# A change to a kernel

A Trainium2 kernel in Tile. Each change is traced through the code before it is run; then its result is given, and at the end why.

## The reference

~~~python
import numpy as np
import jax
import jax.numpy as jnp
def _softmax(x, axis=-1):
    return jax.nn.softmax(x, axis=axis)
def _gelu(x):
    return jax.nn.gelu(x, approximate=True)
def _silu(x):
    return jax.nn.silu(x)
def _sigmoid(x):
    return jax.nn.sigmoid(x)
def _layernorm(x, axis=-1, eps=1e-5):
    m = jnp.mean(x, axis=axis, keepdims=True)
    v = jnp.var(x, axis=axis, keepdims=True)
    return (x - m) / jnp.sqrt(v + eps)
def _scatter_add(tgt, idx, src, axis=0):
    return tgt.at[idx].add(src)
def _segment_sum(src, seg, n):
    return jax.ops.segment_sum(src, seg, n)
kernel_name = 'mk_adj_resnorm_d1_adj_512_30ed13'
def setup_inputs(seed: int = 0):
    np.random.seed(seed)
    _w = jnp.asarray
    def _rec_inputs():
        import jax
        import jax.numpy as jnp
        _gk = jax.random.key(seed)
        x = -0.0002928 + 1 * jax.random.normal(jax.random.fold_in(_gk, 1), (4096, 512), jnp.float32)
        _w = (1.0 + jnp.arange(4096, dtype=jnp.float32)) ** -0.5
        _w = _w / _w.mean()
        _pij = jnp.clip(0.00390625 * _w[:, None] * _w[None, :], 0.0, 1.0)
        _a = jax.random.uniform(jax.random.fold_in(_gk, 2), (4096, 4096)) < _pij
        _a = jnp.logical_or(_a, jnp.eye(4096, dtype=bool))
        _af = _a.astype(jnp.float32)
        _af = _af * jax.random.uniform(jax.random.fold_in(_gk, 3), (4096, 4096), jnp.float32, 0.05, 1e+09)
        adj = _af
        return x, adj
    x, adj = _rec_inputs()
    def _L0_gnn_setup():
        import jax, jax.numpy as jnp
        import numpy as np
        N_HEADS = 4
        N_HIDDEN = 512
        SLOPE = 0.01
        NEG = -1000000000.0
        key = jax.random.key(seed)
        k1, k2, k3, k4 = jax.random.split(key, 4)
        N, F_IN = (8192, 512)
        h = jax.random.normal(k1, (N, F_IN), dtype=jnp.float32)
        W = jax.random.normal(k2, (F_IN, N_HIDDEN * N_HEADS), dtype=jnp.float32) * 0.05
        a = jax.random.normal(k3, (N_HEADS, 2 * N_HIDDEN, 1), dtype=jnp.float32) * 0.05
        adj_mat = jnp.where(jax.random.uniform(k4, (N, N)) < 0.01, 0.0, NEG).astype(jnp.float32)
        return {'h': h, 'adj_mat': adj_mat, 'W': W, 'a': a}
    _L0_gnn_all = _L0_gnn_setup()
    _L0_gnn_in = {k: v for k, v in _L0_gnn_all.items() if k in ('W', 'a', )}
    del _L0_gnn_all
    return {
        "x": x,
        "adj": adj,
        "L0_gnn_W": _L0_gnn_in["W"],
        "L0_gnn_a": _L0_gnn_in["a"],
    }
def reference(x, adj, L0_gnn_W, L0_gnn_a):
    import jax
    import jax.numpy as jnp
    def _L0_gnn_ref(h, adj_mat, W, a):
        import jax, jax.numpy as jnp
        import numpy as np
        N_HEADS = 4
        N_HIDDEN = 512
        SLOPE = 0.01
        NEG = -1000000000.0
        N = h.shape[0]
        ht = (h @ W).reshape(N, N_HEADS, N_HIDDEN).transpose(1, 0, 2)
        a_src = a[:, :N_HIDDEN, 0]
        a_dst = a[:, N_HIDDEN:, 0]
        src = jnp.einsum('hnd,hd->hn', ht, a_src)
        dst = jnp.einsum('hnd,hd->hn', ht, a_dst)
        e = jax.nn.leaky_relu(src[:, :, None] + dst[:, None, :], SLOPE) + adj_mat[None]
        att = jax.nn.softmax(e, axis=-1)
        h_prime = jnp.einsum('hij,hjd->hid', att, ht)
        return h_prime.mean(axis=0)
    x = _layernorm(x + _L0_gnn_ref(x, adj, L0_gnn_W, L0_gnn_a), axis=-1)
    return x
~~~

## The kernel

This version passes the check below.

~~~python
from contextlib import ExitStack
import concourse.bass as bass
import concourse.tile as tile
from concourse import mybir
from concourse.bass import ds, ts
from concourse.masks import make_identity
from concourse._compat import with_exitstack
F32 = mybir.dt.float32
U32 = mybir.dt.uint32
I32 = mybir.dt.int32
AF = mybir.ActivationFunctionType
OP = mybir.AluOpType
AX = mybir.AxisListType
SLOPE = 0.01
EPS = 1e-5
LOWEST = -3.4028234663852886e38
HINTED = tuple(getattr(mybir.EngineType, name) for name in ("PE", "Activation", "DVE", "Pool"))
P = 128
C = 512
E = 32
E_EARLY = 16
E_LAST = 64
EARLY = 18
LAST = 4
@with_exitstack
def gat_resnorm_kernel(
    ctx: ExitStack,
    tc: tile.TileContext,
    x: bass.AP,
    adj: bass.AP,
    W: bass.AP,
    a: bass.AP,
    out: bass.AP,
):
    nc = tc.nc
    N, D = x.shape
    H = a.shape[0]
    KB = D // P
    NB = N // P
    ctx.enter_context(tc.manual_schedule())
    keep = ctx.enter_context(tc.tile_pool(name="keep", bufs=1))
    ident = keep.tile([P, P], F32, name="ident")
    v = keep.tile([P, KB, 2 * H], F32, name="v")
    n_bad = keep.tile([1, NB], I32, name="n_bad")
    any_bad = keep.tile([1, 1], I32, name="any_bad")
    leading_rows(tc, x, adj, W, a, out, ident, v, n_bad, any_bad)
    flag = nc.values_load(any_bad[0:1, 0:1], min_val=0, max_val=N)
    with tc.If(flag > 0, preferred_fallthrough_block=True, label="general"):
        general(tc, x, adj, W, out, ident, v, n_bad)
@with_exitstack
def leading_rows(ctx, tc, x, adj, W, a, out, ident, v, n_bad, any_bad):
    nc = tc.nc
    N, D = x.shape
    H = a.shape[0]
    KB, NB = D // P, N // P
    AHEAD = 5
    Q = 4
    PIECES = 4
    LATE = NB - Q
    BEHIND = LATE - Q
    once = ctx.enter_context(tc.tile_pool(name="once", bufs=1))
    adj_pool = ctx.enter_context(tc.tile_pool(name="adj_pool", bufs=AHEAD + 1))
    y_pool = ctx.enter_context(tc.tile_pool(name="y_pool", bufs=4))
    lead_pool = ctx.enter_context(tc.tile_pool(name="lead_pool", bufs=1))
    LEADS = (8, 8, LAST)
    small = ctx.enter_context(tc.tile_pool(name="small", bufs=5))
    rows = ctx.enter_context(tc.tile_pool(name="rows", bufs=2))
    psum = ctx.enter_context(tc.tile_pool(name="psum", bufs=4, space=bass.MemoryType.PSUM))
    adj_rows = adj.rearrange("(p nb) m -> nb p m", nb=NB)
    spans = ((E_EARLY, 0, EARLY), (E, EARLY, NB - LAST), (E_LAST, NB - LAST, NB))
    adj_segs = {e: adj.rearrange("n (s e) -> (n s) e", e=e) for e, _, _ in spans}
    x_rows = x.rearrange("(p nb) d -> p nb d", nb=NB)
    out_rows = out.rearrange("(p nb) d -> p nb d", nb=NB)
    w_blocks = W.rearrange("(p kb) (h d) -> p (kb h) d", p=P, h=H)
    once.tile([P, 24], F32, name="pad")
    hold = once.tile([P, NB, D], F32, name="hold")
    w_at = NB - KB * H
    w_sum = once.tile([P, KB, D], F32, name="w_sum")
    a_rows = once.tile([2 * H, D], F32, name="a_rows")
    once.tile([P, 32], F32, name="pad_end")
    adj_t = {}
    def pieces(ib):
        return PIECES if ib == NB - 1 else 2 if ib >= LATE else 1
    def load_adj(ib):
        if 0 <= ib < NB:
            t = adj_t[ib] = adj_pool.tile([P, N], F32, name="adj_t")
            n = pieces(ib)
            for k in range(n):
                nc.sync.dma_start(t[:, ts(k, N // n)], adj_rows[ib][:, ts(k, N // n)])
    def load_x(lo, n):
        nc.sync.dma_start(hold[:, ds(lo, n), :], x_rows[:, ds(lo, n), :])
    def load_w(kb, n):
        nc.sync.dma_start(hold[:, ds(w_at + kb * H, n * H), :], w_blocks[:, ds(kb * H, n * H), :])
    load_adj(0)
    for s in range(2):
        for h in range(0, H, H // 2):
            nc.scalar.dma_start(
                a_rows[ds(s * H + h, H // 2), :], a[ds(h, H // 2), ts(s, D), :].rearrange("h d o -> h (d o)")
            )
    for kb in range(0, KB, 2):
        load_w(kb, 2)
        load_adj(kb // 2 + 1)
    for ib in range(KB // 2 + 1, AHEAD):
        load_adj(ib)
    load_x(0, Q)
    make_identity(nc, ident)
    first = once.tile([P, NB], U32, name="first")
    for e, lo, hi in spans:
        nc.gpsimd.iota(
            first[:, lo:hi], pattern=[[N // e, hi - lo]], base=lo * N // e, channel_multiplier=NB * N // e
        )
    ones = once.tile([P, P], F32, name="ones")
    nc.gpsimd.memset(ones, 1.0)
    width = once.tile([P, len(spans)], U32, name="width")
    for k, (e, _, _) in enumerate(spans):
        nc.gpsimd.iota(width[:, k : k + 1], pattern=[[0, 1]], base=e, channel_multiplier=0)
    power = once.tile([P, 3], F32, name="power")
    nc.gpsimd.memset(power, -0.5)
    eps = once.tile([P, 1], F32, name="eps")
    nc.gpsimd.memset(eps, EPS)
    top = once.tile([P, NB, 8], F32, name="top")
    inner = once.tile([P, NB, 8], F32, name="inner")
    xx = once.tile([P, NB], F32, name="xx")
    nm = once.tile([P, NB], F32, name="nm")
    sd = once.tile([P, NB], F32, name="sd")
    lead_by = once.tile([P, 1], F32, name="lead_by")
    def span_of(ib):
        return next(k for k, (_, lo, hi) in enumerate(spans) if lo <= ib < hi)
    seg_of, at_of, lead_of, y_t, yt_of, o_ps = {}, {}, {}, {}, {}, {}
    def segment_maxima(ib, lo, hi):
        e = spans[span_of(ib)][0]
        if lo == 0:
            seg_of[ib] = small.tile([P, N // e], F32, name=f"seg{e}", bufs=2)
        n = max(pieces(ib), 2)
        for k in range(lo * n // PIECES, hi * n // PIECES):
            nc.vector.tensor_reduce(
                seg_of[ib][:, ts(k, N // e // n)],
                adj_t[ib][:, ts(k, N // n)].rearrange("p (s e) -> p s e", e=e), axis=AX.X, op=OP.max,
            )
    def find_segment(ib):
        seg = seg_of.pop(ib)
        nc.vector.max(out=top[:, ib, :], in_=seg)
        at = at_of[ib] = small.tile([P, 8], U32, name="at")
        nc.vector.max_index(at, top[:, ib, :], seg)
        if ib < NB - 1:
            fetch_segment(ib)
    def fetch_segment(ib):
        at = at_of.pop(ib)
        row = small.tile([P, 1], U32, name="row")
        nc.gpsimd.tensor_tensor(row, at[:, 0:1], first[:, ib : ib + 1], op=OP.add)
        k = span_of(ib)
        e = spans[k][0]
        lead = lead_pool.tile([P, e], F32, name=f"lead{e}", bufs=LEADS[k])
        nc.gpsimd.indirect_dma_start(
            out=lead, out_offset=None, in_=adj_segs[e],
            in_offset=bass.IndirectOffsetOnAxis(ap=row[:, :1], axis=0),
        )
        lead_of[ib] = lead
        if ib < NB - 1:
            start = at_of[ib] = small.tile([P, 1], U32, name="start")
            nc.gpsimd.tensor_tensor(start, at[:, 0:1], width[:, k : k + 1], op=OP.mult)
    def gather_rows(ib, col):
        y = y_t[ib] = y_pool.tile([P, D], F32, name="y")
        nc.gpsimd.indirect_dma_start(
            out=y, out_offset=None, in_=x,
            in_offset=bass.IndirectOffsetOnAxis(ap=col[:, :1], axis=0),
        )
    def find_inner(ib):
        nc.vector.max(out=inner[:, ib, :], in_=lead_of[ib])
    def find_column(ib):
        if ib < BEHIND:
            find_inner(ib)
        within = small.tile([P, 8], U32, name="within")
        nc.vector.max_index(within, top[:, ib, :], lead_of[ib])
        col = small.tile([P, 1], U32, name="col")
        nc.gpsimd.tensor_tensor(col, at_of.pop(ib), within[:, 0:1], op=OP.add)
        gather_rows(ib, col)
    def find_column_in_row(ib):
        col = small.tile([P, 8], U32, name="col")
        nc.vector.max_index(col, top[:, ib, :], adj_t[ib])
        gather_rows(ib, col)
    def turn(ib):
        y = y_t.pop(ib)
        tp = psum.tile([P, KB, P], F32, name="tp", bufs=2)
        for kb in range(KB):
            nc.tensor.transpose(tp[:, kb, :], y[:, ds(kb, P, KB)], ident)
        yt = yt_of[ib] = rows.tile([P, KB, P], F32, name="yt")
        nc.scalar.copy(yt, tp)
    def residual(ib):
        start = ib not in o_ps
        if start:
            o_ps[ib] = psum.tile([P, D], F32, name="o")
        nc.tensor.matmul(o_ps[ib], ident, hold[:, ib, :], start=start, stop=False)
    def products(ib, lo=0, hi=KB):
        start = ib not in o_ps
        if start:
            o_ps[ib] = psum.tile([P, D], F32, name="o")
        for kb in range(lo, hi):
            nc.tensor.matmul(
                o_ps[ib], yt_of[ib][:, kb, :], w_sum[:, kb, :],
                start=(start and kb == 0), stop=(kb == KB - 1),
            )
    def row_norm(ib):
        sq = rows.tile([P, D], F32, name="sq")
        nc.scalar.activation(sq, hold[:, ib, :], AF.Square, accum_out=xx[:, ib : ib + 1])
    def put_by(ib):
        if ib == BEHIND:
            o_ps["by"] = adj_pool.tile([P, N // D, D], F32, name="adj_t")
        nc.scalar.copy(o_ps["by"][:, ib - BEHIND, :], o_ps.pop(ib))
    def add_x(engine, ib):
        o = o_ps[ib] = o_ps["by"][:, ib - BEHIND, :]
        engine.tensor_add(o, o, hold[:, ib, :])
    def stats(ib):
        o, i = o_ps[ib], slice(ib, ib + 1)
        sq = rows.tile([P, D], F32, name="sq")
        nc.scalar.activation(sq, o, AF.Identity, scale=-1.0 / D, accum_out=nm[:, i])
        sq = rows.tile([P, D], F32, name="sq")
        nc.scalar.activation(sq, o, AF.Square, bias=nm[:, i], accum_out=sd[:, i])
    def rstd(i):
        nc.gpsimd.tensor_scalar(sd[:, i], sd[:, i], 1.0 / D, EPS, op0=OP.mult, op1=OP.add)
        nc.gpsimd.tensor_tensor(sd[:, i], sd[:, i], power[:, : i.stop - i.start], op=OP.pow)
        nc.gpsimd.tensor_mul(nm[:, i], nm[:, i], sd[:, i])
    def finish(ib):
        i = slice(ib, ib + 1)
        nc.scalar.activation(hold[:, ib, :], o_ps.pop(ib), AF.Identity, bias=nm[:, i], scale=sd[:, i])
    def residual_in_halves(ib):
        o_ps[ib] = [psum.tile([P, D // 2], F32, name="o") for _ in range(2)]
        for k, o in enumerate(o_ps[ib]):
            nc.tensor.matmul(o, ident, hold[:, ib, ts(k, D // 2)], start=True, stop=False)
    def products_of_half(ib, k):
        for kb in range(KB):
            nc.tensor.matmul(
                o_ps[ib][k], yt_of[ib][:, kb, :], w_sum[:, kb, ts(k, D // 2)],
                start=False, stop=(kb == KB - 1),
            )
    mean_var, rt = {}, {}
    def moments(ib):
        if ib < NB - 1:
            st = small.tile([P, nc.vector.BN_STATS_DIM], F32, name="st", bufs=2)
            nc.vector.bn_stats(st, o_ps[ib])
        else:
            st = halves_st
        mv = mean_var[ib] = small.tile([P, nc.vector.BN_AGGR_DIM], F32, name="mv", bufs=3)
        nc.vector.bn_aggr(mv, st)
        r = rt[ib] = sd[:, ib : ib + 1]
        nc.scalar.activation(r, mv[:, 1:2], AF.Sqrt, bias=eps)
    def factor(ib, shift=False):
        nc.vector.reciprocal(rt[ib], rt[ib])
        if shift:
            nc.vector.scalar_tensor_tensor(
                nm[:, ib : ib + 1], mean_var[ib][:, 0:1], -1.0, rt[ib], op0=OP.mult, op1=OP.mult
            )
    def normalise(ib, o, columns=slice(0, D)):
        nc.vector.tensor_scalar(
            hold[:, ib, columns], o, mean_var[ib][:, 0:1], rt[ib], op0=OP.subtract, op1=OP.mult
        )
    halves_st = once.tile([P, 2, nc.vector.BN_STATS_DIM], F32, name="halves_st")
    def stats_of_half(ib, k):
        nc.vector.bn_stats(halves_st[:, k, :], o_ps[ib][k])
    def finish_in_halves(ib):
        halves, i = o_ps.pop(ib), slice(ib, ib + 1)
        normalise(ib, halves[0], slice(0, D // 2))
        nc.scalar.activation(hold[:, ib, D // 2 :], halves[1], AF.Identity, bias=nm[:, i], scale=sd[:, i])
    def store(queue, lo, n):
        queue.dma_start(out_rows[:, ds(lo, n), :], hold[:, ds(lo, n), :])
    def mean_of_heads(kb):
        o = psum.tile([P, D], F32, name="o")
        for h in range(H):
            nc.tensor.matmul(o, ident, hold[:, w_at + kb * H + h, :], start=(h == 0), stop=(h == H - 1))
        nc.scalar.activation(w_sum[:, kb, :], o, AF.Copy, scale=1.0 / H)
    at_d = once.tile([P, KB, 2 * H], F32, name="at_d")
    vn = once.tile([P, 1], F32, name="vn")
    pv = psum.tile([P, KB, 2 * H], F32, name="pv", bufs=1)
    def turn_a():
        tp = psum.tile([P, KB, P], F32, name="tp", bufs=2)
        for k in range(KB):
            nc.tensor.transpose(tp[:, k, : 2 * H], a_rows[:, ts(k, P)], ident[: 2 * H, : 2 * H])
        nc.scalar.copy(at_d, tp[:, :, : 2 * H])
    def turn_w(kb, h):
        tp = psum.tile([P, KB, P], F32, name="tp", bufs=2)
        for k in range(KB):
            nc.tensor.transpose(tp[:, k, :], hold[:, w_at + kb * H + h, ts(k, P)], ident)
        wt = rows.tile([P, KB, P], F32, name="wt")
        nc.scalar.copy(wt, tp)
        return wt
    def head_vector(kb, h, wt):
        for k in range(KB):
            nc.tensor.matmul(
                pv[:, kb, h : 2 * H : H], wt[:, k, :], at_d[:, k, h : 2 * H : H],
                start=(k == 0), stop=(k == KB - 1),
            )
    def head_norms():
        nc.vector.tensor_copy(v, pv)
        vv = once.tile([P, KB, 2 * H], F32, name="vv")
        nc.vector.tensor_mul(vv, v, v)
        pn = psum.tile([P, KB, 2 * H], F32, name="px", bufs=1)
        nc.tensor.matmul(pn, ones, vv, start=True, stop=True)
        n2 = once.tile([P, 2 * H], F32, name="n2")
        nc.vector.tensor_reduce(n2, pn.rearrange("p k c -> p c k"), axis=AX.X, op=OP.add)
        nc.scalar.activation(n2, n2, AF.Sqrt)
        both = once.tile([P, H], F32, name="both")
        nc.vector.tensor_add(both, n2[:, :H], n2[:, H:])
        nc.vector.tensor_reduce(vn, both, axis=AX.X, op=OP.max)
    xg = once.tile([1, 1], F32, name="xg")
    of_bound = {}
    def bound(part):
        if part == 0:
            xm = once.tile([P, 1], F32, name="xm")
            nc.vector.tensor_reduce(xm, xx, axis=AX.X, op=OP.max)
            px = of_bound[0] = psum.tile([1, P], F32, name="px", bufs=1)
            nc.tensor.transpose(px, xm, ident)
        elif part == 1:
            nc.vector.tensor_reduce(xg, of_bound[0], axis=AX.X, op=OP.max)
        elif part == 2:
            pb = of_bound[2] = psum.tile([P, 1], F32, name="px", bufs=1)
            nc.tensor.matmul(pb, ones[0:1, :], xg, start=True, stop=True)
        else:
            nc.vector.tensor_mul(lead_by, of_bound[2], vn)
            nc.vector.tensor_scalar(lead_by, lead_by, 1.05, 110.0, op0=OP.mult, op1=OP.add)
    gap = once.tile([P, NB], F32, name="gap")
    def test():
        a1 = top[:, :, 0]
        nc.vector.tensor_tensor(gap, top[:, :, 1], inner[:, :, 1], op=OP.max)
        size = once.tile([P, NB], F32, name="size")
        nc.vector.scalar_tensor_tensor(size, a1, -1.0, a1, op0=OP.mult, op1=OP.max)
        nc.vector.tensor_sub(gap, a1, gap)
        nc.vector.tensor_scalar(size, size, -(2.0 ** -22), lead_by, op0=OP.mult, op1=OP.subtract)
        nc.vector.scalar_tensor_tensor(gap, gap, 0.9999, size, op0=OP.mult, op1=OP.add)
        nc.vector.tensor_scalar(gap, gap, 0.0, None, op0=OP.is_gt)
    def count():
        pg = psum.tile([1, NB], F32, name="px", bufs=1)
        nc.tensor.matmul(pg, ones[:, 0:1], gap, start=True, stop=True)
        return pg
    def report(pg):
        nc.vector.tensor_scalar(n_bad, pg, -1.0, float(P), op0=OP.mult, op1=OP.add)
        total = once.tile([1, 1], F32, name="total")
        nc.vector.tensor_reduce(total, pg, axis=AX.X, op=OP.add)
        nc.vector.tensor_scalar(any_bad, total, -1.0, float(N), op0=OP.mult, op1=OP.add)
    x_at = {Q - 1: (Q, 2 * Q), 3 * Q - 1: (3 * Q, Q), 4 * Q - 1: (4 * Q, 2 * Q)}
    vectors = [(kb, h) for kb in range(KB) for h in range(H)]
    vectors_at = {t: 2 if t < 3 else 1 for t in range(1, 15)}
    COLUMN, PROJECT, STATS, FINISH = 2, 3, 4, 6
    for t in range(NB):
        if t == NB // 2:
            tc.mark_branch_hint_location("general", engines=HINTED)
        if t in x_at:
            load_x(*x_at[t])
        if t + AHEAD == NB - 1:
            load_x(LATE, Q)
        load_adj(t + AHEAD)
        middle = 1 if t == NB - 1 else 2
        segment_maxima(t, 0, middle)
        if t >= COLUMN:
            find_column(t - COLUMN)
        segment_maxima(t, middle, PIECES)
        pair = FINISH <= t < BEHIND + FINISH and t % 2 == 0
        if pair:
            rstd(slice(t - FINISH, t - FINISH + 2))
        if t == NB - 1:
            for ib in (BEHIND, BEHIND + 2):
                load_x(ib, 2)
        find_segment(t)
        if t < 2:
            mean_of_heads(t)
        elif t == 2:
            mean_of_heads(2)
            mean_of_heads(3)
        if t == 0:
            turn_a()
        turned = [(*vectors[0], turn_w(*vectors.pop(0))) for _ in range(vectors_at.get(t, 0))]
        if t == 16:
            head_norms()
        ib = t - PROJECT
        if t == NB - 1:
            for late in range(LATE, NB):
                row_norm(late)
        if t == NB - 2:
            residual(LATE)
            residual(LATE + 1)
        if ib >= 0:
            turn(ib)
            if ib > BEHIND:
                products(ib - 1, KB - 1, KB)
            if ib < BEHIND:
                residual(ib)
        for some in turned:
            head_vector(*some)
        if ib >= 0:
            products(ib, 0, KB if ib < BEHIND else KB - 1)
        if t >= BEHIND + STATS:
            put_by(t - STATS)
        elif t >= STATS:
            stats(t - STATS)
            row_norm(t - STATS)
        if pair:
            finish(t - FINISH)
            finish(t - FINISH + 1)
    for ib in range(BEHIND, LATE):
        row_norm(ib)
    nc.scalar.activation(xx, xx, AF.Sqrt)
    for ib in range(0, 2 * Q, Q):
        store(nc.sync, ib, Q)
    for ib in range(2 * Q, 4 * Q, 2):
        store(nc.sync, ib, 2)
    for ib in range(4 * Q, BEHIND, Q):
        store(nc.sync, ib, Q)
    add_x(nc.gpsimd, BEHIND)
    find_column(NB - 2)
    fetch_segment(NB - 1)
    add_x(nc.gpsimd, BEHIND + 1)
    find_column_in_row(NB - 1)
    add_x(nc.gpsimd, BEHIND + 2)
    products(LATE, KB - 1, KB)
    turn(NB - 3)
    residual_in_halves(NB - 1)
    products(NB - 3, 0, 1)
    stats(BEHIND)
    bound(0)
    moments(LATE)
    bound(1)
    products(NB - 3, 1, KB - 1)
    bound(2)
    stats(BEHIND + 1)
    factor(LATE)
    normalise(LATE, o_ps.pop(LATE))
    for ib in range(BEHIND, NB):
        find_inner(ib)
    bound(3)
    test()
    turn(NB - 2)
    stats(BEHIND + 2)
    rstd(slice(BEHIND, BEHIND + 3))
    products(NB - 3, KB - 1, KB)
    pg = count()
    products(NB - 2, 0, KB - 1)
    report(pg)
    moments(NB - 3)
    factor(NB - 3)
    normalise(NB - 3, o_ps.pop(NB - 3))
    turn(NB - 1)
    products(NB - 2, KB - 1, KB)
    add_x(nc.vector, LATE - 1)
    finish(BEHIND)
    finish(BEHIND + 1)
    moments(LATE - 1)
    finish(BEHIND + 2)
    products_of_half(NB - 1, 0)
    products_of_half(NB - 1, 1)
    nc.vector.tensor_add(hold[:, NB - 2, :], o_ps[NB - 2], hold[:, NB - 2, :])
    o_ps[NB - 2] = hold[:, NB - 2, :]
    moments(NB - 2)
    factor(LATE - 1, shift=True)
    finish(LATE - 1)
    stats_of_half(NB - 1, 0)
    factor(NB - 2)
    normalise(NB - 2, o_ps.pop(NB - 2))
    stats_of_half(NB - 1, 1)
    moments(NB - 1)
    factor(NB - 1, shift=True)
    finish_in_halves(NB - 1)
    for ib, n in ((LATE, 2), (BEHIND, 2), (BEHIND + 2, 2), (NB - 2, 1)):
        store(nc.sync, ib, n)
    store(nc.sync, NB - 1, 1)
@with_exitstack
def general(ctx, tc, x, adj, W, out, ident, v, n_bad):
    nc = tc.nc
    N, D = x.shape
    KB, NB, NCH, Q = D // P, N // P, N // C, C // P
    H = v.shape[2] // 2
    const = ctx.enter_context(tc.tile_pool(name="const", bufs=1))
    x_sb = const.tile([P, NB, D], F32, name="x_sb")
    dst_b = const.tile([P, H, N], F32, name="dst_b")
    src = const.tile([P, NB, H], F32, name="src")
    w_sb = const.tile([P, KB, H * D], F32, name="w_sb")
    x_blocks = x.rearrange("(nb p) d -> p nb d", p=P)
    w_blocks = W.rearrange("(kb p) m -> p kb m", p=P)
    with ExitStack() as pre:
        sd_all = pre.enter_context(tc.tile_pool(name="all", bufs=1)).tile([2 * H, N], F32, name="sd_all")
        two = pre.enter_context(tc.tile_pool(name="two", bufs=2))
        pps = pre.enter_context(tc.tile_pool(name="pps", bufs=2, space=bass.MemoryType.PSUM))
        for g in range(NCH):
            nc.gpsimd.dma_start(x_sb[:, ts(g, Q), :], x_blocks[:, ts(g, Q), :])
        for kb in range(KB):
            nc.gpsimd.dma_start(w_sb[:, kb, :], w_blocks[:, kb, :])
        for g in range(NCH):
            xT = two.tile([P, KB, C], F32, name="xT")
            for q in range(Q):
                ps = pps.tile([P, KB, P], F32, name="ps_x")
                for kb in range(KB):
                    nc.tensor.transpose(ps[:, kb, :], x_sb[:, g * Q + q, ds(kb, P, KB)], ident)
                nc.scalar.copy(xT[:, :, ts(q, P)], ps)
            ps = pps.tile([2 * H, C], F32, name="ps_sd")
            for kb in range(KB):
                nc.tensor.matmul(ps, v[:, kb, :], xT[:, kb, :], start=(kb == 0), stop=(kb == KB - 1))
            sd = sd_all[:, ts(g, C)]
            nc.vector.tensor_copy(sd, ps)
            for h in range(H):
                pb = pps.tile([P, C], F32, name="ps_b")
                one_hot = ident[: 2 * H, H + h : H + h + 1].to_broadcast([2 * H, P])
                nc.tensor.matmul(pb, one_hot, sd, start=True, stop=True)
                nc.vector.tensor_copy(dst_b[:, h, ts(g, C)], pb)
        for g in range(NCH):
            pt = pps.tile([P, Q, 2 * H], F32, name="ps_s")
            for q in range(Q):
                rows_of = sd_all[:, ds(g * Q + q, P, NB)]
                nc.tensor.transpose(pt[:, q, :], rows_of, ident[: 2 * H, : 2 * H])
            nc.vector.tensor_copy(src[:, ts(g, Q), :], pt[:, :, :H])
    score = ctx.enter_context(tc.tile_pool(name="score", bufs=1))
    turned = ctx.enter_context(tc.tile_pool(name="turned", bufs=2))
    stat = ctx.enter_context(tc.tile_pool(name="stat", bufs=2))
    psum = ctx.enter_context(tc.tile_pool(name="psum_g", bufs=2, space=bass.MemoryType.PSUM))
    def block(ib):
        src_i = stat.tile([P, H], F32, name="src_i", bufs=1)
        nc.vector.tensor_copy(src_i, src[:, ds(ib, 1), :].rearrange("p o h -> p (o h)"))
        held = psum.tile([P, D], F32, name="o_ps", bufs=1)
        adj_t = score.tile([P, N], F32, name="adj_g")
        nc.gpsimd.dma_start(adj_t, adj[ds(ib, P, NB), :])
        for h in range(H):
            s = score.tile([P, N], F32, name="s")
            nc.scalar.activation(s, dst_b[:, h, :], AF.Identity, bias=src_i[:, h : h + 1])
            nc.vector.scalar_tensor_tensor(s, s, SLOPE, s, op0=OP.mult, op1=OP.max)
            m = stat.tile([P, 1], F32, name="m")
            nc.vector.tensor_tensor_reduce(
                out=s, in0=s, in1=adj_t, scale=1.0, scalar=LOWEST, op0=OP.add, op1=OP.max, accum_out=m
            )
            nc.vector.tensor_scalar_mul(m, m, -1.0)
            z = stat.tile([P, 1], F32, name="z")
            nc.scalar.activation(s, s, AF.Exp, bias=m, accum_out=z)
            y_ps = psum.tile([P, D], F32, name="y_ps")
            for c in range(NCH):
                ps = psum.tile([P, Q, P], F32, name="pt_ps")
                for q in range(Q):
                    nc.tensor.transpose(ps[:, q, :], s[:, ds(c * C + q * P, P)], ident)
                pt = turned.tile([P, Q, P], F32, name="pt")
                (nc.scalar.copy if c % 2 else nc.vector.tensor_copy)(pt, ps)
                for q in range(Q):
                    nc.tensor.matmul(
                        y_ps, pt[:, q, :], x_sb[:, c * Q + q, :],
                        start=(c == 0 and q == 0), stop=(c == NCH - 1 and q == Q - 1),
                    )
            nc.vector.tensor_scalar_mul(z, z, float(H))
            nc.vector.reciprocal(z, z)
            y = turned.tile([P, D], F32, name="y_g")
            nc.vector.tensor_scalar_mul(y, y_ps, z)
            ps = psum.tile([P, Q, P], F32, name="pt_ps")
            for q in range(Q):
                nc.tensor.transpose(ps[:, q, :], y[:, ts(q, P)], ident)
            yt = turned.tile([P, KB, P], F32, name="pt")
            nc.scalar.copy(yt, ps)
            for kb in range(KB):
                nc.tensor.matmul(
                    held, yt[:, kb, :], w_sb[:, kb, ts(h, D)],
                    start=(h == 0 and kb == 0), stop=(h == H - 1 and kb == KB - 1),
                )
        r = turned.tile([P, D], F32, name="y_g")
        nc.gpsimd.dma_start(r, x[ds(ib, P, NB), :])
        nc.vector.tensor_add(r, r, held)
        st = stat.tile([P, nc.vector.BN_STATS_DIM], F32, name="st_g")
        nc.vector.bn_stats(st, r)
        mv = stat.tile([P, nc.vector.BN_AGGR_DIM], F32, name="mv_g")
        nc.vector.bn_aggr(mv, st)
        sd = stat.tile([P, 1], F32, name="sd_g")
        nc.vector.tensor_scalar_add(sd, mv[:, 1:2], EPS)
        nc.scalar.activation(sd, sd, AF.Sqrt)
        nc.vector.reciprocal(sd, sd)
        nc.vector.tensor_scalar(r, r, mv[:, 0:1], sd, op0=OP.subtract, op1=OP.mult)
        nc.gpsimd.dma_start(out[ds(ib, P, NB), :], r)
    with tc.For_i(0, NB, 1) as ib:
        of_block = stat.tile([1, 1], I32, name="of_block", bufs=1)
        nc.vector.tensor_copy(of_block, n_bad[0:1, ds(ib, 1)])
        here = nc.values_load(of_block[0:1, 0:1], min_val=0, max_val=P)
        with tc.If(here > 0):
            block(ib)
_INS = ['x', 'adj', 'L0_gnn_W', 'L0_gnn_a']
_OUTS = [((4096, 512), 'float32')]
def kernel(**inputs):
    import numpy as _np
    import concourse.bacc as _bacc
    import concourse.tile as _tile
    from concourse import mybir as _mybir
    from concourse.bass_utils import run_bass_kernel_spmd as _run
    nc = _bacc.Bacc("TRN2", target_bir_lowering=False, num_devices=1)
    arrays, args = {}, []
    for name in _INS:
        a = _np.ascontiguousarray(inputs[name])
        arrays[f"in_{name}_dram"] = a
        args.append(nc.dram_tensor(f"in_{name}_dram", a.shape, _mybir.dt.from_np(a.dtype), kind="ExternalInput").ap())
    for i, (shape, dtype) in enumerate(_OUTS):
        dt = _mybir.dt.from_np(_np.dtype(dtype))
        args.append(nc.dram_tensor(f"out_{i}_dram", shape, dt, kind="ExternalOutput").ap())
    with _tile.TileContext(nc) as tc:
        gat_resnorm_kernel(tc, *args)
    r = _run(nc, [arrays], core_ids=[0])
    got = tuple(r.results[0][f"out_{i}_dram"] for i in range(len(_OUTS)))
    return got[0]
~~~

## The check

Each version is built for the chip and then run in the instruction-level simulator with its race detector on. The run must end, and the outputs must be finite and agree with the reference within bounds. A version can fail by a data race, a semaphore race, a deadlock, NaN or inf, wrong values, a read of memory that it has not written, or a refusal by the build. The simulator fills memory that was never written with NaN and refuses most reads of bytes that still belong to an earlier tile. Tile gives a tile its slot at its first write; tiles of one tag take their slots in the order in which the code first writes them, while other ready work may be reordered; a deadlock over slots is found when the kernel is built.

## Change 1, to the kernel above

~~~diff
--- before.py
+++ after.py
@@ -58,8 +58,9 @@
     PIECES = 4
     LATE = NB - Q
     BEHIND = LATE - Q
+    SLOTS = AHEAD + 1
+    PAIRED = range(4, 18)
     once = ctx.enter_context(tc.tile_pool(name="once", bufs=1))
-    adj_pool = ctx.enter_context(tc.tile_pool(name="adj_pool", bufs=AHEAD + 1))
     y_pool = ctx.enter_context(tc.tile_pool(name="y_pool", bufs=4))
     lead_pool = ctx.enter_context(tc.tile_pool(name="lead_pool", bufs=1))
     LEADS = (8, 8, LAST)
@@ -68,11 +69,13 @@
     psum = ctx.enter_context(tc.tile_pool(name="psum", bufs=4, space=bass.MemoryType.PSUM))
     adj_rows = adj.rearrange("(p nb) m -> nb p m", nb=NB)
     spans = ((E_EARLY, 0, EARLY), (E, EARLY, NB - LAST), (E_LAST, NB - LAST, NB))
+    adj_pairs = adj.rearrange("(p nb) m -> p nb m", nb=NB)
     adj_segs = {e: adj.rearrange("n (s e) -> (n s) e", e=e) for e, _, _ in spans}
     x_rows = x.rearrange("(p nb) d -> p nb d", nb=NB)
     out_rows = out.rearrange("(p nb) d -> p nb d", nb=NB)
     w_blocks = W.rearrange("(p kb) (h d) -> p (kb h) d", p=P, h=H)
     once.tile([P, 24], F32, name="pad")
+    ring = once.tile([P, SLOTS, N], F32, name="adj_t")
     hold = once.tile([P, NB, D], F32, name="hold")
     w_at = NB - KB * H
     w_sum = once.tile([P, KB, D], F32, name="w_sum")
@@ -81,9 +84,14 @@
     adj_t = {}
     def pieces(ib):
         return PIECES if ib == NB - 1 else 2 if ib >= LATE else 1
+    def load_pair(ib):
+        slot = ib % SLOTS
+        for k in range(2):
+            adj_t[ib + k] = ring[:, slot + k, :]
+        nc.sync.dma_start(ring[:, ds(slot, 2), :], adj_pairs[:, ds(ib, 2), :])
     def load_adj(ib):
         if 0 <= ib < NB:
-            t = adj_t[ib] = adj_pool.tile([P, N], F32, name="adj_t")
+            t = adj_t[ib] = ring[:, ib % SLOTS, :]
             n = pieces(ib)
             for k in range(n):
                 nc.sync.dma_start(t[:, ts(k, N // n)], adj_rows[ib][:, ts(k, N // n)])
@@ -92,16 +100,14 @@
     def load_w(kb, n):
         nc.sync.dma_start(hold[:, ds(w_at + kb * H, n * H), :], w_blocks[:, ds(kb * H, n * H), :])
     load_adj(0)
-    for s in range(2):
-        for h in range(0, H, H // 2):
-            nc.scalar.dma_start(
-                a_rows[ds(s * H + h, H // 2), :], a[ds(h, H // 2), ts(s, D), :].rearrange("h d o -> h (d o)")
-            )
+    for s, h, n in ((0, 0, H), (1, 0, H // 2), (1, H // 2, H // 2)):
+        nc.scalar.dma_start(a_rows[ds(s * H + h, n), :], a[ds(h, n), ts(s, D), :].rearrange("h d o -> h (d o)"))
     for kb in range(0, KB, 2):
         load_w(kb, 2)
         load_adj(kb // 2 + 1)
-    for ib in range(KB // 2 + 1, AHEAD):
+    for ib in range(KB // 2 + 1, PAIRED[0]):
         load_adj(ib)
+    load_pair(PAIRED[0])
     load_x(0, Q)
     make_identity(nc, ident)
     first = once.tile([P, NB], U32, name="first")
@@ -205,7 +211,7 @@
         nc.scalar.activation(sq, hold[:, ib, :], AF.Square, accum_out=xx[:, ib : ib + 1])
     def put_by(ib):
         if ib == BEHIND:
-            o_ps["by"] = adj_pool.tile([P, N // D, D], F32, name="adj_t")
+            o_ps["by"] = ring[:, (ib + 2) % SLOTS, :].rearrange("p (b d) -> p b d", d=D)
         nc.scalar.copy(o_ps["by"][:, ib - BEHIND, :], o_ps.pop(ib))
     def add_x(engine, ib):
         o = o_ps[ib] = o_ps["by"][:, ib - BEHIND, :]
@@ -340,22 +346,33 @@
     vectors = [(kb, h) for kb in range(KB) for h in range(H)]
     vectors_at = {t: 2 if t < 3 else 1 for t in range(1, 15)}
     COLUMN, PROJECT, STATS, FINISH = 2, 3, 4, 6
+    SLACK = range(5, PAIRED[-1] + 4)
     for t in range(NB):
+        steps = [t - 1] if t in SLACK else [t]
+        if t == SLACK[0]:
+            steps = []
+        elif t == SLACK[-1] + 1:
+            steps = [t - 1, t]
         if t == NB // 2:
             tc.mark_branch_hint_location("general", engines=HINTED)
         if t in x_at:
             load_x(*x_at[t])
         if t + AHEAD == NB - 1:
             load_x(LATE, Q)
-        load_adj(t + AHEAD)
+        if t + AHEAD in PAIRED[2:]:
+            if t % 2 == 0:
+                load_pair(t + AHEAD - 1)
+        else:
+            load_adj(t + AHEAD)
         middle = 1 if t == NB - 1 else 2
         segment_maxima(t, 0, middle)
-        if t >= COLUMN:
-            find_column(t - COLUMN)
+        for u in steps:
+            if u >= COLUMN:
+                find_column(u - COLUMN)
         segment_maxima(t, middle, PIECES)
-        pair = FINISH <= t < BEHIND + FINISH and t % 2 == 0
-        if pair:
-            rstd(slice(t - FINISH, t - FINISH + 2))
+        pairs = [u - FINISH for u in steps if FINISH <= u < BEHIND + FINISH and u % 2 == 0]
+        for ib in pairs:
+            rstd(slice(ib, ib + 2))
         if t == NB - 1:
             for ib in (BEHIND, BEHIND + 2):
                 load_x(ib, 2)
@@ -370,31 +387,35 @@
         turned = [(*vectors[0], turn_w(*vectors.pop(0))) for _ in range(vectors_at.get(t, 0))]
         if t == 16:
             head_norms()
-        ib = t - PROJECT
         if t == NB - 1:
             for late in range(LATE, NB):
                 row_norm(late)
         if t == NB - 2:
             residual(LATE)
             residual(LATE + 1)
-        if ib >= 0:
-            turn(ib)
-            if ib > BEHIND:
-                products(ib - 1, KB - 1, KB)
-            if ib < BEHIND:
-                residual(ib)
+        for u in steps:
+            ib = u - PROJECT
+            if ib >= 0:
+                turn(ib)
+                if ib > BEHIND:
+                    products(ib - 1, KB - 1, KB)
+                if ib < BEHIND:
+                    residual(ib)
+            for some in turned:
+                head_vector(*some)
+            turned = []
+            if ib >= 0:
+                products(ib, 0, KB if ib < BEHIND else KB - 1)
+            if u >= BEHIND + STATS:
+                put_by(u - STATS)
+            elif u >= STATS:
+                stats(u - STATS)
+                row_norm(u - STATS)
         for some in turned:
             head_vector(*some)
-        if ib >= 0:
-            products(ib, 0, KB if ib < BEHIND else KB - 1)
-        if t >= BEHIND + STATS:
-            put_by(t - STATS)
-        elif t >= STATS:
-            stats(t - STATS)
-            row_norm(t - STATS)
-        if pair:
-            finish(t - FINISH)
-            finish(t - FINISH + 1)
+        for ib in pairs:
+            finish(ib)
+            finish(ib + 1)
     for ib in range(BEHIND, LATE):
         row_norm(ib)
     nc.scalar.activation(xx, xx, AF.Sqrt)
~~~

### Trace

1. The hunks, in order.
- `SLOTS = 6`, `PAIRED = range(4, 18)`; `adj_pool` (6 × 16 KiB) is removed.
- `adj_pairs` is a DRAM view; `ring` [128, 6, 4096] F32 in `once` takes 96 KiB.
- `load_pair` writes two ring planes with one DMA; `load_adj` writes plane `ib % 6`.
- The `a_rows` loads become three DMAs; the prologue loads the pair (4, 5).
- `put_by` takes plane `(24 + 2) % 6` in place of a pool tile.
- `SLACK` and `steps` delay the later stages by one trip; loads become pairs; `pairs` replaces `pair`.
- The turn, products and stats code runs per `u`; `finish` runs after all steps.

2. Sizes: N = 4096, NB = 32, KB = H = 4, LATE = 28, BEHIND = 24. Six 16 KiB tiles become one 96 KiB tile, so growth is nil. The source of `load_pair` is two consecutive rows per partition, 32 KiB, into two consecutive planes on the same partition. Dim 0 alone steps partitions, and slots 4, 0, 2, ... never reach plane 6. Legal.

3. `a_rows`: (0, 0, 4) fills rows 0–3, (1, 0, 2) rows 4–5, (1, 2, 2) rows 6–7. All eight rows are written before `turn_a`.

4. Ring loads. Prologue: row 0, rows 1 and 2 beside W, row 3 (`range(3, 4)`), then pair 4–5. At t=0, `t + AHEAD` is 5 and `PAIRED[2:]` is `range(6, 18)`, so the `else` branch runs `load_adj(5)` and writes plane 5 a second time. Is this a write race? Both DMAs write the same ring bytes of a tracked tile, and Tile orders write after write by semaphores; the second carries row 5 too. It is a wasted load with unchanged values.

5. Later loads: t=2 loads 6–7 into planes 0–1, after the maxima of rows 0 and 1 at t=0 and 1. t=4 loads 8–9 into planes 2–3, after rows 2 and 3. t=12 loads 16–17 into planes 4–5, after rows 10 and 11. Odd t from 1 to 11 loads nothing. t=13 loads row 18 into plane 0, whose row 12 was read at t=12. t=26 loads row 31 into plane 1, after row 25. Each row is loaded before its own trip, each overwrite follows the old readers in code, and the access history of the tile gives the waits.

6. `put_by`: plane 2 last held row 26, read at t=26; row 32 does not exist. The first write to plane 2 as `by` is at t=28. Rows 28–31 sit in planes 4, 5, 0, 1, so `find_column_in_row(31)` still reads plane 1 intact. Only blocks 0–3 are written, and only those are read by `add_x`. No unwritten read here.

7. Steps: t=4 gives [4], t=5 gives [], t=6 gives [5], t=20 gives [19], t=21 gives [20, 21], t=22 gives [22]. Each u occurs exactly once and in order.

8. Small buffers. `start` of row ib is made at t=ib and read at most at ib+3: three or four live against five. `lead16` and `lead32` have eight slots; row 18's `lead32` is read at t=21 and its slot is wanted by row 26. At t=21 `find_column(18)` and `find_column(19)` gather two `y` tiles; y[19] takes the slot of y[15], turned at t=19 (u=18), and y[16] was turned at t=20. With y[17] three are live against four.

9. `turned`: vectors run t=1..14. At t=5 the empty steps reach the trailing `for some in turned`. At other t the first step consumes it and sets `turned = []`. All sixteen heads precede `load_x(16, 8)` at t=15, and `head_norms` at t=16 follows the last `head_vector`.

10. PSUM tag `o`, four slots. A normal even u holds u-6, u-5, u-4 and u-3, then `finish` frees two: exactly four. At t=7 (u=6) that is rows 0–3, fitting.

11. At t=21, `pairs` is [14]. In u=20 `residual(17)` makes live rows 14, 15, 16, 17. In u=21 `residual(18)` wants a fifth slot, while `finish(14)` and `finish(15)` are written after the whole step loop. Before, `finish(14)` came in code before `residual(18)`. Does this deadlock?

12. The wait is PE `residual(18)` on the release of o[14], whose last reader is `finish(14)` on ScalarE. Ahead of it on ScalarE: the yt copy of 17, `stats(16)`, `row_norm(16)`, the yt copy of 18, `stats(17)`, `row_norm(17)`. The copy of 18 needs `turn(18)`'s transposes, which PE issues before `residual(18)`. `stats(17)` needs `products(17)`, also before it. `rstd(14:16)` on GpSimd needs `stats(15)`, from t=20. The gathers of y[18] and y[19] ahead on that queue need VectorE searches and freed y slots, none tied to o[18]. So no edge leads from `finish(14)` back to `residual(18)`, even with every engine in code order.

13. The remaining condition is the builder under `tc.manual_schedule()`. The slot goes at the first write, and ready work on other engines may pass a first write that lacks a slot. `finish(14)` is ready without o[18], so it can be placed. Only a strictly global code order would stick, and the printed lines do not show one.

14. Other tags at t=21: `tp` and `yt` each have two slots; yt[17] is consumed by `products(17)` before `residual(18)`, and yt[18] takes the slot of yt[16]. `sq` stays on ScalarE. `rstd(16:18)` is at t=22, after `stats(17)` at t=21.

15. Tail: from t=22 steps are [t], so the order for rows 19–31 is as before. Live `o` rows at t=22 are 16–19, then `finish(16)` and `finish(17)` free two. At t=30 rows 26, 28, 29, 27 make four, and `put_by(26)` frees one. The end section is unchanged.

16. Weighing: data, coverage, ring reuse and engine legality close. The riskiest place is the fifth `o` tile at t=21, closed by `finish(ib)` depending on nothing after `residual(18)`. A slot deadlock at build is the alternative should allocation follow one global code order. A pass is the forecast.

Verdict before the run: it passes the check (chance of passing: 70 in 100).

### Result

The version passed the check.

## Why change 1 passed

A near version read memory that it had not written, or went out of bounds:

~~~text
RuntimeError: Attempt to read data for sbuf tensor sd_121 (id: 23) accessed memory that's partially uninitialized
~~~

From that version to this one:

~~~diff
--- before.py
+++ after.py
@@ -75,6 +75,6 @@
     out_rows = out.rearrange("(p nb) d -> p nb d", nb=NB)
     w_blocks = W.rearrange("(p kb) (h d) -> p (kb h) d", p=P, h=H)
+    once.tile([P, 24], F32, name="pad")
     ring = once.tile([P, SLOTS, N], F32, name="adj_t")
-    once.tile([P, 24], F32, name="pad")
     hold = once.tile([P, NB, D], F32, name="hold")
     w_at = NB - KB * H
@@ -347,5 +347,5 @@
     vectors_at = {t: 2 if t < 3 else 1 for t in range(1, 15)}
     COLUMN, PROJECT, STATS, FINISH = 2, 3, 4, 6
-    SLACK = range(5, PAIRED[-1] + 3)
+    SLACK = range(5, PAIRED[-1] + 4)
     for t in range(NB):
         steps = [t - 1] if t in SLACK else [t]
~~~

`rstd(slice(ib, ib + 2))` is issued before the step loop of its trip, while `stats` runs inside that loop. Each pair therefore needs both `stats` calls finished in earlier trips. The catch-up trip, which runs two steps, is where this could break.

With `SLACK = range(5, PAIRED[-1] + 4)` the range is 5 to 20, so t=20 runs u=19 and t=21 runs [20, 21]. At t=21 `pairs` is [14]. `stats(14)` ran at t=19 and `stats(15)` at t=20, so both columns of `sd` are written. The next pair, 16, comes at t=22, after `stats(17)` at t=21.

The near version had `PAIRED[-1] + 3`: 5 to 19, with catch-up trip t=20 running [19, 20]. There `pairs` is also [14], but `stats(15)` belongs to u=19 of that same trip and is written after `rstd(slice(14, 16))`. Column 14 of `sd` was written and column 15 was not, which fits "partially uninitialized" on `sd_121`. The message names no instruction; the likely reader is the first `tensor_scalar` in `rstd`. The moved `pad` tile changes no such order.

The rule comes from the code: the first u of the catch-up trip must be even. The message shows the breach.

On a chip. No chip run of this version is shown, and a pass in the simulator leaves that open.

The trace in hindsight. The forecast was right. Step 12 holds the deciding fact, "needs `stats(15)`, from t=20", though it is used there to look for a deadlock, not for an unwritten read. Step 14 checks the following pair, 16, in the same way. The final weighing ranks the fifth `o` tile as the main risk and leaves this order out.

Recounted: slots of the pairs, `load_adj(5)` at t=0, plane 2 free by t=28, sixteen head vectors, four live `o` tiles at t=7, t=22 and t=30.

Step 13 rests on a guess about slot assignment under `tc.manual_schedule()`; the pass settles that the fifth `o` tile at t=21 causes no build deadlock here. It also settles the doubled load of row 5 for the checker.

To carry over. When a loop's later stages are delayed and then caught up with two steps in one trip, check the catch-up trip for work hoisted ahead of the step loop: a paired read there must have both its producers in earlier trips, which depends on the parity of the first step.
